# First full version of a cross-attention plus top-2 mixture-of-experts layer in direct Bass: folded LayerNorm, sorted token routing and a rolled expert loop with hand-placed semaphores

A Trainium2 kernel in raw Bass, reviewed for correctness before it was run.

## The reference

~~~python
import numpy as np
import jax
import jax.numpy as jnp
def _softmax(x, axis=-1):
    return jax.nn.softmax(x, axis=axis)
def _gelu(x):
    return jax.nn.gelu(x, approximate=True)
def _silu(x):
    return jax.nn.silu(x)
def _sigmoid(x):
    return jax.nn.sigmoid(x)
def _layernorm(x, axis=-1, eps=1e-05):
    m = jnp.mean(x, axis=axis, keepdims=True)
    v = jnp.var(x, axis=axis, keepdims=True)
    return (x - m) / jnp.sqrt(v + eps)
def _scatter_add(tgt, idx, src, axis=0):
    return tgt.at[idx].add(src)
def _segment_sum(src, seg, n):
    return jax.ops.segment_sum(src, seg, n)
kernel_name = 'mk_xattn_ffn_d1_seqx_r4_502e00'
def setup_inputs(seed: int=0):
    np.random.seed(seed)
    _w = jnp.asarray
    def _rec_inputs():
        import jax
        import jax.numpy as jnp
        _rk = jax.random.key(seed)
        x = 7.22e-05 + 1 * jax.random.normal(jax.random.fold_in(_rk, 1), (2, 1024, 256), jnp.float32)
        _lenS = 1024 - jax.random.randint(jax.random.fold_in(_rk, 7), (2,), 0, max(1, 1024 // 4) + 1, jnp.int32)
        _lenS2 = 154 - jax.random.randint(jax.random.fold_in(_rk, 8), (2,), 0, max(1, 154 // 4) + 1, jnp.int32)
        _ctx_1024P = jax.random.normal(jax.random.fold_in(_rk, 11), (2, 16, 256), jnp.float32)
        _ctx_1024c = jax.random.dirichlet(jax.random.fold_in(_rk, 511), 0.3 * jnp.ones((16,), jnp.float32), (2, 154))
        _ctx_1024t = jnp.einsum('bsk,bkd->bsd', _ctx_1024c, _ctx_1024P)
        _ctx_1024t = _ctx_1024t * jax.lax.rsqrt(jnp.mean(jnp.square(_ctx_1024t)) + 1e-12) * 0.953939
        ctx_1024 = -1.52775e-05 + 0.999936 * (_ctx_1024t + 0.3 * jax.random.normal(jax.random.fold_in(_rk, 611), (2, 154, 256), jnp.float32))
        _validS = jnp.arange(1024)[None, :] < _lenS[:, None]
        _validS2 = jnp.arange(154)[None, :] < _lenS2[:, None]
        _causal = jnp.tril(jnp.ones((1024, 1024), dtype=bool))
        mask_BxSxS2_bk0 = jnp.logical_not(jnp.broadcast_to(_validS2[:, None, :], (2, 1024, 154)))
        return (x, ctx_1024, mask_BxSxS2_bk0)
    x, ctx_1024, mask_BxSxS2_bk0 = _rec_inputs()
    def _L0_xattn_setup():
        import jax, jax.numpy as jnp
        import numpy as np
        B, TQ, TK, D, ATTN = (16, 128, 512, 256, 256)
        key = jax.random.key(seed)
        k1, k2, k3, k4 = jax.random.split(key, 4)
        dec_out = jax.random.normal(k1, (B, TQ, D), dtype=jnp.float32)
        enc_out = jax.random.normal(k2, (B, TK, D), dtype=jnp.float32)
        enc_mask = jax.random.randint(k3, (B, TQ, TK), 0, 2) == 1
        W_attn = jax.random.normal(k4, (ATTN, 2 * D), dtype=jnp.float32) * (np.sqrt(6.0) * np.sqrt(6.0 / (2 * D + ATTN)))
        return {'dec_out': dec_out, 'enc_out': enc_out, 'enc_mask': enc_mask, 'W_attn': W_attn}
    _L0_xattn_all = _L0_xattn_setup()
    _L0_xattn_in = {k: v for k, v in _L0_xattn_all.items() if k in ('W_attn',)}
    del _L0_xattn_all
    def _L0_ffn_setup():
        import jax, jax.numpy as jnp
        import numpy as np
        D = 256
        H = 256
        E = 8
        K = 2
        I = 2 * 256
        ROUTE_SCALE = 1.0
        key = jax.random.key(seed)
        ks = jax.random.split(key, 12)
        s = lambda *sh: 1.0 / np.sqrt(sh[-1])
        return {'x': jax.random.normal(ks[0], (1, 512, D), jnp.float32), 'gate_w': jax.random.normal(ks[1], (E, D), jnp.float32) * s(E, D), 'w1': jax.random.normal(ks[2], (E, H, D), jnp.float32) * s(H, D), 'b1': jax.random.normal(ks[3], (E, H), jnp.float32) * 0.01, 'w2': jax.random.normal(ks[4], (E, D, H), jnp.float32) * s(D, H), 'b2': jax.random.normal(ks[5], (E, D), jnp.float32) * 0.01, 'w3': jax.random.normal(ks[6], (E, H, D), jnp.float32) * s(H, D), 'b3': jax.random.normal(ks[7], (E, H), jnp.float32) * 0.01, 'sw1': jax.random.normal(ks[8], (I, D), jnp.float32) * s(I, D), 'sw2': jax.random.normal(ks[9], (I, D), jnp.float32) * s(I, D), 'sw3': jax.random.normal(ks[10], (D, I), jnp.float32) * s(D, I)}
    _L0_ffn_all = _L0_ffn_setup()
    _L0_ffn_in = {k: v for k, v in _L0_ffn_all.items() if k in ('gate_w', 'w1', 'b1', 'w2', 'b2', 'w3', 'b3', 'sw1', 'sw2', 'sw3')}
    del _L0_ffn_all
    return {'x': x, 'ctx_1024': ctx_1024, 'mask_BxSxS2_bk0': mask_BxSxS2_bk0, 'L0_xattn_W_attn': _L0_xattn_in['W_attn'], 'L0_ffn_gate_w': _L0_ffn_in['gate_w'], 'L0_ffn_w1': _L0_ffn_in['w1'], 'L0_ffn_b1': _L0_ffn_in['b1'], 'L0_ffn_w2': _L0_ffn_in['w2'], 'L0_ffn_b2': _L0_ffn_in['b2'], 'L0_ffn_w3': _L0_ffn_in['w3'], 'L0_ffn_b3': _L0_ffn_in['b3'], 'L0_ffn_sw1': _L0_ffn_in['sw1'], 'L0_ffn_sw2': _L0_ffn_in['sw2'], 'L0_ffn_sw3': _L0_ffn_in['sw3']}
def reference(x, ctx_1024, mask_BxSxS2_bk0, L0_xattn_W_attn, L0_ffn_gate_w, L0_ffn_w1, L0_ffn_b1, L0_ffn_w2, L0_ffn_b2, L0_ffn_w3, L0_ffn_b3, L0_ffn_sw1, L0_ffn_sw2, L0_ffn_sw3):
    import jax
    import jax.numpy as jnp
    def _L0_xattn_ref(dec_out, enc_out, enc_mask, W_attn):
        import jax, jax.numpy as jnp
        import numpy as np
        B, TQ, TK, D, ATTN = (16, 128, 512, 256, 256)
        attn = jnp.einsum('bqd,bkd->bqk', dec_out, enc_out)
        attn = jnp.where(enc_mask, -jnp.inf, attn)
        attn = jax.nn.softmax(attn, axis=2)
        context = jnp.einsum('bqk,bkd->bqd', attn, enc_out)
        cat = jnp.concatenate([context, dec_out], axis=2)
        output = jnp.einsum('bqf,af->bqa', cat, W_attn)
        return output
    def _L0_ffn_ref(x, gate_w, w1, b1, w2, b2, w3, b3, sw1, sw2, sw3):
        import jax, jax.numpy as jnp
        import numpy as np
        D = 256
        H = 256
        E = 8
        K = 2
        I = 2 * 256
        ROUTE_SCALE = 1.0
        B, S, _ = x.shape
        xt = x.reshape(-1, D)
        logits = xt @ gate_w.T
        scores = jax.nn.softmax(logits.astype(jnp.float32), axis=-1)
        top_vals, idx = jax.lax.top_k(scores, K)
        weights = jnp.take_along_axis(scores, idx, axis=1).astype(x.dtype) * ROUTE_SCALE
        xs = xt[:, None, :] * weights[:, :, None]
        y = jnp.zeros_like(xt)
        for e in range(E):
            mask = (idx == e).astype(x.dtype)
            h = jax.nn.silu(jnp.einsum('tkd,hd->tkh', xs, w1[e]) + b1[e])
            x2 = jnp.einsum('tkh,dh->tkd', h, w2[e]) + b2[e]
            x3 = jnp.einsum('tkd,hd->tkh', xs, w3[e]) + b3[e]
            y = y + jnp.sum(x2 * x3 * mask[:, :, None], axis=1)
        z = jax.nn.silu(xt @ sw1.T) * (xt @ sw2.T) @ sw3.T
        return (y + z).reshape(B, S, D)
    x = x + _L0_xattn_ref(_layernorm(x, axis=-1), ctx_1024, mask_BxSxS2_bk0, L0_xattn_W_attn)
    x = x + _L0_ffn_ref(_layernorm(x, axis=-1), L0_ffn_gate_w, L0_ffn_w1, L0_ffn_b1, L0_ffn_w2, L0_ffn_b2, L0_ffn_w3, L0_ffn_b3, L0_ffn_sw1, L0_ffn_sw2, L0_ffn_sw3)
    return x
_drawn_inputs = setup_inputs
def setup_inputs(seed=0):
    import zlib
    import numpy as np
    out = dict(_drawn_inputs(seed))
    spreads = {}
    factors = {'L0_ffn_gate_w': 2.896, 'L0_ffn_b1': 64.0, 'L0_ffn_b2': 37.698, 'L0_ffn_b3': 64.0}
    for name, (base, spread) in spreads.items():
        noise = np.random.default_rng([zlib.crc32(name.encode()), seed]).standard_normal(out[name].shape)
        drawn = base * np.exp(spread * noise) if base else spread * noise
        out[name] = jnp.asarray(drawn.astype(out[name].dtype))
    for name, factor in factors.items():
        out[name] = (out[name] * factor).astype(out[name].dtype)
    return out
~~~

## The kernel

A first version; none has passed the check yet.

The kernel computes the whole layer on one core in fp32. It folds LayerNorm into centred context and weight matrices, applies the output projection to the context before attention, and interleaves attention with the shared FFN through one `ORDER` list that every compute engine follows. Tokens are ranked per expert with triangular and all-ones matmuls, scattered to 128-row slots in DRAM, run through 39 expert slots in a three-deep software pipeline with runtime expert indices, then gathered back and added. SBUF is kept in budget by laying the late-phase buffers over the attention-phase arena.

~~~python
import numpy as np
import concourse.bass as bass
from concourse import mybir
from contextlib import ExitStack
F32 = mybir.dt.float32
BF16 = mybir.dt.bfloat16
I32 = mybir.dt.int32
U8 = mybir.dt.uint8
U32 = mybir.dt.uint32
ALU = mybir.AluOpType
ACT = mybir.ActivationFunctionType
AX = mybir.AxisListType
B, S, KEYS, D = 2, 1024, 154, 256
H, E, TOP, I = 256, 8, 2, 512
P = 128
KD = D // P
TILES = B * S // P
G = 4
GROUPS = TILES // G
GT = G * P
IC = I // P
SLOTS = TOP * TILES + E - 1
U = 3
assert SLOTS % U == 0
XR = 8
GR = 4
EPS = 1e-5
FAR = -1e30
ORDER = [("qk", 0), ("pt", 0), ("pv", 0), ("ht", 0)]
ORDER += [("qk", 1), ("s", 0, 0), ("pt", 1), ("s", 0, 1), ("pv", 1), ("s", 0, 2), ("ht", 1)]
ORDER += [("qk", 2), ("s", 0, 3), ("pt", 2), ("zo", 0), ("pv", 2), ("s", 1, 0), ("ht", 2)]
ORDER += [("qk", 3), ("s", 1, 1), ("pt", 3), ("s", 1, 2), ("pv", 3), ("s", 1, 3), ("ht", 3)]
ORDER += [("choose",), ("zo", 1), ("place",)]
ORDER += [("xs", 0), ("s", 2, 0), ("xs", 1), ("s", 2, 1), ("xs", 2), ("s", 2, 2), ("xs", 3), ("s", 2, 3)]
ORDER += [("xs", 4), ("zo", 2), ("xs", 5), ("xs", 6), ("xs", 7)]
ORDER += [("s", 3, 0), ("s", 3, 1), ("s", 3, 2), ("s", 3, 3), ("zo", 3)]
def build(nc, x_in, xt_in, ctx_in, mask_in, wa_in, wb_in, gate_in, w13_in, b13_in, w2_in, b2_in,
          sw1_in, sw2_in, sw3_in, out, xs_dram, ys_dram):
    stack = ExitStack()
    with stack:
        def sb(name, shape, dt=F32):
            return stack.enter_context(nc.sbuf_tensor(name, shape, dt))
        def ps(name, shape, dt=F32):
            return stack.enter_context(nc.psum_tensor(name, shape, dt))
        def sem(name):
            return stack.enter_context(nc.semaphore(name))
        ident = sb("ident", [P, P])
        before = sb("before", [P, P], BF16)
        ones = sb("ones", [P, P], BF16)
        expert8 = sb("expert8", [P, E])
        slot_no = sb("slot_no", [1, SLOTS])
        half = sb("half", [P, G])
        zeros = sb("zeros", [P, D])
        w13 = sb("w13", [P, E, KD, 2 * H])
        w2 = sb("w2", [P, E, KD, D])
        sw1 = sb("sw1", [P, KD, I])
        sw2 = sb("sw2", [P, KD, I])
        sw3 = sb("sw3", [P, IC, D])
        b13 = sb("b13", [P, E, 2 * H])
        b2 = sb("b2", [P, E, D])
        gate = sb("gate", [P, KD, E])
        waT = sb("waT", [P, KD, D])
        wb = sb("wb", [P, KD, D])
        wbT = sb("wbT", [P, KD, D])
        def views(name, sizes, arena=None):
            n = sum(int(np.prod(shape)) for shape in sizes.values())
            arena = arena if arena is not None else sb(name, [P, n])
            found, at = {}, 0
            for key, shape in sizes.items():
                size = int(np.prod(shape))
                ap = arena[:, at:at + size]
                if len(shape) > 1:
                    names = "abcd"[:len(shape)]
                    ap = ap.rearrange(f"p ({' '.join(names)}) -> p {' '.join(names)}", **dict(zip(names, shape)))
                found[key] = ap
                at += size
            return arena, found
        arena, early = views("arena", {
            "ctx": (B, 2, D), "ctxc": (B, 2, D), "ctxT": (B, KD, 2 * P), "ctxcT": (B, KD, 2 * P), "ew": (B, 2, D),
            "xT": (KD, 2, GT), "masked": (G, KEYS), "expd": (G, KEYS), "prob": (G, 2 * P), "probT": (2, GT)})
        _, late = views("arena", {
            "xs": (XR, D), "xin": (U, D), "xinT": (U, KD, P), "u13": (U, 2 * H), "h1": (U, H), "h1T": (U, KD, P),
            "x2": (U, D), "y": (U, D), "yg": (GR, TOP, D)}, arena)
        ctx, ctxc, ctxT, ctxcT, ew = (early[k] for k in ("ctx", "ctxc", "ctxT", "ctxcT", "ew"))
        xT, masked, expd, prob, probT = (early[k] for k in ("xT", "masked", "expd", "prob", "probT"))
        xs, xin, xinT, u13, h1, h1T, x2, y, yg = late.values()
        x = sb("x", [P, TILES, D])
        mask = sb("mask", [P, TILES, KEYS], U8)
        h = sb("h", [P, TILES, D])
        hT = sb("hT", [P, GROUPS, KD, GT])
        bstat = sb("bstat", [P, 6])
        wstat = sb("wstat", [P, 6, 6])
        wmean = sb("wmean", [P, 6, 2])
        stat = sb("stat", [P, G, 6])
        mean = sb("mean", [P, 2, G, 2])
        vare = sb("vare", [P, 2, G])
        rstd = sb("rstd", [P, 2, G])
        top = sb("top", [P, G])
        nbias = sb("nbias", [P, G])
        total = sb("total", [P, G])
        scaled = sb("scaled", [P, G])
        rinv = sb("rinv", [P, G])
        gated = sb("gated", [P, 2, GT])
        hz = sb("hz", [P, IC, GT])
        logit = sb("logit", [P, TILES, E])
        best = sb("best", [P, TOP, TILES])
        equal = sb("equal", [P, TILES, E])
        number = sb("number", [P, TILES])
        chosen = sb("chosen", [P, TOP, TILES, E])
        rest = sb("rest", [P, TILES, E])
        expl = sb("expl", [P, TILES, E])
        part = sb("part", [P, TILES, E])
        weight = sb("weight", [P, TOP, TILES])
        lsum = sb("lsum", [P, TILES])
        either = sb("either", [P, TILES + 1, E], BF16)
        count = sb("count", [P, E], I32)
        ntile = sb("ntile", [P, E], I32)
        cum = sb("cum", [P, 4, E // 2 + E])
        base = sb("base", [P, E])
        spot = sb("spot", [P, TILES, E])
        place = sb("place", [P, TOP, TILES])
        place_i = sb("place_i", [P, TOP, TILES], U32)
        ended = sb("ended", [1, SLOTS, E])
        owner_f = sb("owner_f", [1, SLOTS])
        owner = sb("owner", [1, SLOTS], I32)
        pA = ps("pA", [P, G, D])
        pT = ps("pT", [P, 2, 512])
        pZ = ps("pZ", [P, 2, 512])
        pO = ps("pO", [P, G, D])
        pU = [pA[:, 0:2, :].rearrange("p a b -> p (a b)"), pA[:, 2:4, :].rearrange("p a b -> p (a b)"), pT[:, 0, :]]
        pXT = pT[:, 1, 0:KD * P]
        pHT = pZ[:, 0, 0:KD * P]
        p2 = [pZ[:, 1, 0:D], pO[:, 0, :], pO[:, 2, :]]
        s_const = sem("s_const")
        s_sel = sem("s_sel")
        s_x = [sem(f"s_xload{g}") for g in range(GROUPS)]
        s_xT = [sem(f"s_xT{g}") for g in range(2)]
        s_ctx = sem("s_ctx")
        s_ctx0 = sem("s_ctx0")
        s_wa = sem("s_wa")
        s_mask = sem("s_mask")
        s_gate = sem("s_gate")
        s_sw = sem("s_sw")
        s_we = sem("s_we")
        s_fill = sem("s_fill")
        s_center = sem("s_center")
        s_prepT = sem("s_prepT")
        s_prepE = sem("s_prepE")
        s_ewT = sem("s_ewT")
        s_ew = sem("s_ew")
        s_var = sem("s_var")
        s_eps = sem("s_eps")
        s_rstd = sem("s_rstd")
        s_qk = sem("s_qk")
        s_masked = sem("s_masked")
        s_nbias = sem("s_nbias")
        s_exp = sem("s_exp")
        s_prob = sem("s_prob")
        s_pt = sem("s_pt")
        s_ptA = sem("s_ptA")
        s_ptD = sem("s_ptD")
        s_pv = sem("s_pv")
        s_x1 = sem("s_x1")
        s_h = sem("s_h")
        s_ht = sem("s_ht")
        s_hTa = sem("s_hTa")
        s_hTd = sem("s_hTd")
        s_lg = sem("s_lg")
        s_logit = sem("s_logit")
        s_z1 = sem("s_z1")
        s_z2 = sem("s_z2")
        s_gated = sem("s_gated")
        s_hz = sem("s_hz")
        s_zo = sem("s_zo")
        s_zadd = sem("s_zadd")
        s_lmax = sem("s_lmax")
        s_expl = sem("s_expl")
        s_either = sem("s_either")
        s_rank = sem("s_rank")
        s_owner = sem("s_owner")
        s_xs = sem("s_xs")
        s_scat = [sem(f"s_scat{i}") for i in range(XR)]
        s_xin = [sem(f"s_xin{i}") for i in range(U)]
        s_xinP = sem("s_xinP")
        s_xinT = sem("s_xinT")
        s_u = sem("s_u")
        s_u13 = sem("s_u13")
        s_h1 = sem("s_h1")
        s_h1P = sem("s_h1P")
        s_h1T = sem("s_h1T")
        s_p2 = sem("s_p2")
        s_x2 = sem("s_x2")
        s_y = sem("s_y")
        s_yout = [sem(f"s_yout{i}") for i in range(U)]
        s_yg = [sem(f"s_yg{i}") for i in range(GR)]
        s_sum = sem("s_sum")
        s_out = sem("s_out")
        s_dve = sem("s_dve")
        xT_v = xt_in.rearrange("(k p) n -> p k n", p=P)
        x_v = x_in.rearrange("(t p) d -> p t d", p=P)
        xs_v = xs_dram.rearrange("(j p) d -> j p d", p=P)
        ys_v = ys_dram.rearrange("(j p) d -> j p d", p=P)
        out_v = out.rearrange("(t p) d -> t p d", p=P)
        block = stack.enter_context(nc.Block())
        @block.sync
        def _(sp):
            def load_group(g):
                if g >= 2:
                    sp.wait_ge(s_pv, g - 1)
                sp.dma_start(xT[:, :, g % 2, :], xT_v[:, :, g * GT:(g + 1) * GT]).then_inc(s_xT[g % 2], 16)
                sp.dma_start(x[:, g * G:(g + 1) * G, :], x_v[:, g * G:(g + 1) * G, :]).then_inc(s_x[g], 16)
            sp.wait_ge(s_ctx0, 1)
            sp.dma_start(ctx[:, :, 0, :], ctx_in[:, 0:P, :].rearrange("b p d -> p b d")).then_inc(s_ctx, 16)
            sp.dma_start(ctx[0:KEYS - P, :, 1, :], ctx_in[:, P:KEYS, :].rearrange("b p d -> p b d")).then_inc(s_ctx, 16)
            load_group(0)
            sp.dma_start(mask[:], mask_in).then_inc(s_mask, 16)
            sp.dma_start(gate[:], gate_in).then_inc(s_gate, 16)
            load_group(1)
            sp.dma_start(sw1[:], sw1_in).then_inc(s_sw, 16)
            sp.dma_start(sw2[:], sw2_in).then_inc(s_sw, 16)
            sp.dma_start(sw3[:], sw3_in).then_inc(s_sw, 16)
            load_group(2)
            load_group(3)
            sp.wait_ge(s_const, 1)
            sp.dma_start(xs_dram.rearrange("(j p) d -> p j d", p=P),
                         zeros[:].rearrange("p (o d) -> p o d", o=1).to_broadcast([P, SLOTS, D])).then_inc(s_fill, 16)
            sp.dma_start(w13[:], w13_in).then_inc(s_we, 16)
            sp.dma_start(w2[:], w2_in).then_inc(s_we, 16)
            sp.dma_start(b13[:], b13_in.to_broadcast([P, E, 2 * H])).then_inc(s_we, 16)
            sp.dma_start(b2[:], b2_in.to_broadcast([P, E, D])).then_inc(s_we, 16)
            for i in range(XR):
                sp.wait_ge(s_scat[i], 16 * (TOP * TILES // XR))
            def load(j, s):
                sp.dma_start(xin[:, s, :], xs_v[j]).then_inc(s_xin[s], 16)
            def store(j, s):
                sp.wait_ge(s_y, j + 1)
                sp.dma_start(ys_v[j], y[:, s, :]).then_inc(s_yout[s], 16)
            for j in range(U):
                load(j, j)
            def tile(j, s, first=False, last=False):
                if not last:
                    sp.wait_ge(s_xinP, j + 1)
                    load(j + U, s)
                if not (first and s < 2):
                    store(j - 2, (s + 1) % U)
            for s in range(U):
                tile(s, s, first=True)
            with sp.Fori(1, SLOTS // U - 1) as n:
                for s in range(U):
                    tile(n * U + s, s)
            for s in range(U):
                tile(SLOTS - U + s, s, last=True)
            store(SLOTS - 2, U - 2)
            store(SLOTS - 1, U - 1)
            for t in range(TILES):
                sp.wait_ge(s_sum, t + 1)
                sp.dma_start(out_v[t], x[:, t, :]).then_inc(s_out, 16)
            sp.wait_ge(s_out, 16 * TILES)
        @block.gpsimd
        def _(pool):
            nc.gpsimd.memset(ctx[:], 0.0).then_inc(s_ctx0, 1)
            nc.gpsimd.memset(ident[:], 0.0).then_inc(s_sel, 1)
            nc.gpsimd.memset(ones[:], 1.0).then_inc(s_sel, 1)
            nc.gpsimd.memset(half[:], -0.5).then_inc(s_sel, 1)
            nc.gpsimd.memset(prob[:], 0.0).then_inc(s_sel, 1)
            nc.gpsimd.memset(either[:], 0.0).then_inc(s_sel, 1)
            nc.gpsimd.memset(cum[:], 0.0).then_inc(s_sel, 1)
            nc.gpsimd.iota(expert8[:], pattern=[[1, E]], base=-E, channel_multiplier=0,
                           allow_small_or_imprecise_dtypes=True).then_inc(s_sel, 1)
            nc.gpsimd.iota(slot_no[:], pattern=[[1, SLOTS]], base=0, channel_multiplier=0,
                           allow_small_or_imprecise_dtypes=True).then_inc(s_sel, 1)
            pool.wait_ge(s_sel, 8)
            nc.gpsimd.affine_select(out=ident[:], in_=ident[:], compare_op=ALU.not_equal, fill=1.0, base=0,
                                    pattern=[[-1, P]], channel_multiplier=1).then_inc(s_sel, 1)
            nc.gpsimd.affine_select(out=before[:], in_=ones[:], compare_op=ALU.is_gt, fill=0.0, base=0,
                                    pattern=[[1, P]], channel_multiplier=-1).then_inc(s_sel, 1)
            nc.gpsimd.memset(zeros[:], 0.0).then_inc(s_const, 1)
            for stage in ORDER:
                if stage[0] in ("qk", "pv"):
                    n = 2 * stage[1] + (stage[0] == "pv")
                    if n == 0:
                        pool.wait_ge(s_sel, 10)
                    pool.wait_ge(s_var, n + 1)
                    nc.gpsimd.tensor_tensor(rstd[:, n % 2, :], vare[:, n % 2, :], half[:], ALU.pow).then_inc(s_rstd, 1)
            pool.wait_ge(s_fill, 16)
            for n in range(TOP * TILES):
                t, k = n // TOP, n % TOP
                pool.wait_ge(s_xs, n + 1)
                nc.gpsimd.indirect_dma_start(
                    out=xs_dram, out_offset=bass.IndirectOffsetOnAxis(ap=place_i[:, k, t:t + 1], axis=0),
                    in_=xs[:, n % XR, :], in_offset=None).then_inc(s_scat[n % XR], 16)
            for s in range(U):
                pool.wait_ge(s_yout[s], 16 * (SLOTS // U))
            for t in range(TILES):
                if t >= GR:
                    pool.wait_ge(s_sum, t - GR + 1)
                for k in range(TOP):
                    nc.gpsimd.indirect_dma_start(
                        out=yg[:, t % GR, k, :], out_offset=None, in_=ys_dram,
                        in_offset=bass.IndirectOffsetOnAxis(ap=place_i[:, k, t:t + 1], axis=0)
                    ).then_inc(s_yg[t % GR], 16)
        @block.scalar
        def _(act):
            act.dma_start(waT[:], wa_in).then_inc(s_wa, 16)
            act.dma_start(wb[:], wb_in).then_inc(s_wa, 16)
            for n, (dst, bank) in enumerate([(ctxT[:, 0], 0), (ctxT[:, 1], 1), (ctxcT[:, 0], 0), (ctxcT[:, 1], 1), (wbT[:], 0)]):
                act.wait_ge(s_prepT, n + 1)
                nc.scalar.activation(dst.rearrange("p k n -> p (k n)"), pT[:, bank, :], ACT.Copy).then_inc(s_prepE, 1)
            for b in range(B):
                act.wait_ge(s_ewT, b + 1)
                nc.scalar.activation(ew[:, b].rearrange("p k n -> p (k n)"), pZ[:, b, :], ACT.Copy).then_inc(s_ew, 1)
            n_s = 0
            for stage in ORDER:
                name, g = stage[0], stage[1] if len(stage) > 1 else None
                if name == "qk":
                    act.wait_ge(s_nbias, g + 1)
                    if g:
                        act.wait_ge(s_prob, g)
                    for i in range(G):
                        nc.scalar.activation(expd[:, i, :], masked[:, i, :], ACT.Exp, bias=nbias[:, i:i + 1],
                                             scale=rstd[:, 0, i:i + 1], accum_out=total[:, i:i + 1]).then_inc(s_exp, 1)
                if name == "pt":
                    act.wait_ge(s_pt, g + 1)
                    if g:
                        act.wait_ge(s_pv, g)
                    nc.scalar.activation(probT[:, 0, :], pT[:, 0, :], ACT.Copy).then_inc(s_ptA, 1)
                if name == "ht":
                    act.wait_ge(s_ht, g + 1)
                    nc.scalar.activation(hT[:, g, 0, :], pT[:, 0, :], ACT.Copy).then_inc(s_hTa, 1)
                if name == "s":
                    act.wait_ge(s_z1, n_s + 1)
                    if n_s >= 2:
                        act.wait_ge(s_hz, n_s - 1)
                    nc.scalar.activation(gated[:, n_s % 2, :], pZ[:, 0, :], ACT.Silu).then_inc(s_gated, 1)
                    n_s += 1
                if name == "choose":
                    act.wait_ge(s_lmax, 1)
                    nc.scalar.activation(expl[:], part[:], ACT.Exp).then_inc(s_expl, 1)
            def xin_copy(j, s):
                act.wait_ge(s_xinP, j + 1)
                nc.scalar.activation(xinT[:, s].rearrange("p k n -> p (k n)"), pXT, ACT.Copy).then_inc(s_xinT, 1)
            xin_copy(0, 0)
            xin_copy(1, 1)
            def tile(j, s, more):
                if more:
                    xin_copy(j + 2, (s + 2) % U)
                act.wait_ge(s_u13, j + 1)
                nc.scalar.activation(h1[:, s, :], u13[:, s, 0:H], ACT.Silu).then_inc(s_h1, 1)
            with act.Fori(0, SLOTS // U - 1) as n:
                for s in range(U):
                    tile(n * U + s, s, True)
            for s in range(U):
                tile(SLOTS - U + s, s, s < U - 2)
        @block.tensor
        def _(pe):
            pe.wait_ge(s_sel, 10)
            pe.wait_ge(s_ctx, 32)
            def turn(dst, src):
                return nc.tensor.transpose(dst, src, ident[:])
            for n, (src, bank) in enumerate([(ctx[:, 0], 0), (ctx[:, 1], 1), (ctxc[:, 0], 0), (ctxc[:, 1], 1), (wb, 0)]):
                if n >= 2:
                    pe.wait_ge(s_prepE, n - 1)
                    pe.wait_ge(s_center, min(n - 1, 3))
                for k in range(KD):
                    for c in range(2):
                        last = turn(pT[:, bank, (2 * k + c) * P:(2 * k + c + 1) * P], src[:, c, k * P:(k + 1) * P])
                last.then_inc(s_prepT, 1)
            pe.wait_ge(s_wa, 32)
            for b in range(B):
                for c in range(2):
                    for k in range(KD):
                        last = nc.tensor.matmul(pZ[:, b, c * D:(c + 1) * D], ctxT[:, b, k, c * P:(c + 1) * P], waT[:, k, :],
                                                start=(k == 0), stop=(k == KD - 1))
                last.then_inc(s_ewT, 1)
            pe.wait_ge(s_prepE, 5)
            pe.wait_ge(s_ew, 2)
            n_s = n_z = 0
            for stage in ORDER:
                name, g = stage[0], stage[1] if len(stage) > 1 else None
                b = g // (GROUPS // B) if g is not None else None
                if name == "qk":
                    pe.wait_ge(s_xT[g % 2], 16 * (g // 2 + 1))
                    if g:
                        pe.wait_ge(s_x1, g)
                    for i in range(G):
                        for k in range(KD):
                            last = nc.tensor.matmul(pA[:, i, 0:KEYS], xT[:, k, g % 2, i * P:(i + 1) * P],
                                                    ctxcT[:, b, k, 0:KEYS], start=(k == 0), stop=(k == KD - 1))
                    last.then_inc(s_qk, 1)
                if name == "pt":
                    pe.wait_ge(s_prob, g + 1)
                    if g:
                        pe.wait_ge(s_logit, g)
                    for c in range(2):
                        for i in range(G):
                            last = turn(pT[:, c, i * P:(i + 1) * P], prob[:, i, c * P:(c + 1) * P])
                    last.then_inc(s_pt, 1)
                if name == "pv":
                    pe.wait_ge(s_ptA, g + 1)
                    pe.wait_ge(s_ptD, g + 1)
                    for i in range(G):
                        cols = slice(i * P, (i + 1) * P)
                        for k in range(KD):
                            nc.tensor.matmul(pA[:, i, :], xT[:, k, g % 2, cols], wbT[:, k, :], start=(k == 0), stop=False)
                        for c in range(2):
                            last = nc.tensor.matmul(pA[:, i, :], probT[:, c, cols], ew[:, b, c, :], start=False, stop=(c == 1))
                    last.then_inc(s_pv, 1)
                if name == "ht":
                    pe.wait_ge(s_h, g + 1)
                    for k in range(KD):
                        for i in range(G):
                            last = turn(pT[:, k, i * P:(i + 1) * P], h[:, g * G + i, k * P:(k + 1) * P])
                    last.then_inc(s_ht, 1)
                    pe.wait_ge(s_hTa, g + 1)
                    pe.wait_ge(s_hTd, g + 1)
                    if g == 0:
                        pe.wait_ge(s_gate, 16)
                    for i in range(G):
                        for k in range(KD):
                            last = nc.tensor.matmul(pT[:, 0, i * E:(i + 1) * E], hT[:, g, k, i * P:(i + 1) * P], gate[:, k, :],
                                                    start=(k == 0), stop=(k == KD - 1))
                    last.then_inc(s_lg, 1)
                if name == "s":
                    c = stage[2]
                    if n_s == 0:
                        pe.wait_ge(s_sw, 48)
                    else:
                        pe.wait_ge(s_gated, n_s)
                    for k in range(KD):
                        last = nc.tensor.matmul(pZ[:, 0, :], sw1[:, k, c * P:(c + 1) * P], hT[:, g, k, :],
                                                start=(k == 0), stop=(k == KD - 1))
                    last.then_inc(s_z1, 1)
                    if n_s:
                        pe.wait_ge(s_hz, n_s)
                    for k in range(KD):
                        last = nc.tensor.matmul(pZ[:, 1, :], sw2[:, k, c * P:(c + 1) * P], hT[:, g, k, :],
                                                start=(k == 0), stop=(k == KD - 1))
                    last.then_inc(s_z2, 1)
                    n_s += 1
                if name == "zo":
                    pe.wait_ge(s_hz, n_s)
                    if n_z:
                        pe.wait_ge(s_zadd, n_z)
                    for i in range(G):
                        for c in range(IC):
                            last = nc.tensor.matmul(pO[:, i, :], hz[:, c, i * P:(i + 1) * P], sw3[:, c, :],
                                                    start=(c == 0), stop=(c == IC - 1))
                    last.then_inc(s_zo, 1)
                    n_z += 1
                if name == "place":
                    pe.wait_ge(s_either, 1)
                    cols = (TILES + 1) * E
                    nc.tensor.matmul(pT[:, 0, 0:cols], before[:], either[:].rearrange("p t e -> p (t e)"), start=True, stop=False)
                    for d in range(1, TILES + 1):
                        last = nc.tensor.matmul(pT[:, 0, d * E:cols], ones[:],
                                                either[:, 0:TILES + 1 - d, :].rearrange("p t e -> p (t e)"),
                                                start=False, stop=(d == TILES))
                    last.then_inc(s_rank, 1)
            pe.wait_ge(s_we, 64)
            pe.wait_ge(s_owner, 1)
            pe.wait_ge(s_zadd, GROUPS)
            def owner_of(j):
                return pe.value_load(owner[0:1, bass.ds(j, 1)], min_val=0, max_val=E - 1)
            def turn_in(j, s, n):
                pe.wait_ge(s_xin[s], n)
                if not isinstance(j, int) or j > 0:
                    pe.wait_ge(s_xinT, j)
                for k in range(KD):
                    last = turn(pXT[:, k * P:(k + 1) * P], xin[:, s, k * P:(k + 1) * P])
                last.then_inc(s_xinP, 1)
            def inner(j, s, old):
                e = owner_of(j)
                pe.wait_ge(s_xinT, j + 1)
                if old:
                    pe.wait_ge(s_u13, j + 1 - U)
                for k in range(KD):
                    last = nc.tensor.matmul(pU[s], xinT[:, s, k, :], w13[:, bass.ds(e, 1), k, :], start=(k == 0), stop=(k == KD - 1))
                last.then_inc(s_u, 1)
            def turn_h1(j, s, old):
                pe.wait_ge(s_h1, j + 1)
                if old:
                    pe.wait_ge(s_h1T, j)
                for k in range(KD):
                    last = turn(pHT[:, k * P:(k + 1) * P], h1[:, s, k * P:(k + 1) * P])
                last.then_inc(s_h1P, 1)
            def outer(j, s, old):
                e = owner_of(j)
                pe.wait_ge(s_h1T, j + 1)
                if old:
                    pe.wait_ge(s_x2, j + 2 - U)
                for k in range(KD):
                    last = nc.tensor.matmul(p2[s], h1T[:, s, k, :], w2[:, bass.ds(e, 1), k, :], start=(k == 0), stop=(k == KD - 1))
                last.then_inc(s_p2, 1)
            turn_in(0, 0, 16)
            turn_in(1, 1, 16)
            def tile(j, s, n, first=False, last=False):
                inner(j, s, not first)
                if not (first and s == 0):
                    turn_h1(j - 1, (s + 2) % U, not (first and s == 1))
                if not (last and s >= 1):
                    turn_in(j + 2, (s + 2) % U, 16 * (n + 1 + (s + 2) // U))
                if not (first and s < 2):
                    outer(j - 2, (s + 1) % U, not first)
            for s in range(U):
                tile(s, s, 0, first=True)
            with pe.Fori(1, SLOTS // U - 1) as n:
                for s in range(U):
                    tile(n * U + s, s, n)
            for s in range(U):
                tile(SLOTS - U + s, s, SLOTS // U - 1, last=True)
            turn_h1(SLOTS - 1, U - 1, True)
            outer(SLOTS - 2, U - 2, True)
            outer(SLOTS - 1, U - 1, True)
        @block.vector
        def _(dve):
            chain = [0]
            def link(ins):
                chain[0] += 1
                ins.then_inc(s_dve, 1)
                dve.wait_ge(s_dve, chain[0])
            V = nc.vector
            dve.wait_ge(s_ctx, 32)
            for n in range(4):
                link(V.bn_stats(wstat[:, n, :], ctx[:, n // 2, n % 2, :]))
            for n in range(4):
                link(V.bn_aggr(wmean[:, n, :], wstat[:, n, :]))
            for n in range(4):
                ins = V.tensor_scalar(ctxc[:, n // 2, n % 2, :], ctx[:, n // 2, n % 2, :], wmean[:, n, 0:1], None, ALU.subtract)
                if n % 2:
                    ins.then_inc(s_center, 1)
            dve.wait_ge(s_wa, 32)
            for n in range(KD):
                link(V.bn_stats(wstat[:, 4 + n, :], wb[:, n, :]))
            for n in range(KD):
                link(V.bn_aggr(wmean[:, 4 + n, :], wstat[:, 4 + n, :]))
            for n in range(KD):
                ins = V.tensor_scalar(wb[:, n, :], wb[:, n, :], wmean[:, 4 + n, 0:1], None, ALU.subtract)
            ins.then_inc(s_center, 1)
            dve.wait_ge(s_sel, 10)
            def variances(g, which):
                for i in range(G):
                    ins = V.bn_stats(stat[:, i, :], x[:, g * G + i, :])
                link(ins)
                for i in range(G):
                    ins = V.bn_aggr(mean[:, which, i, :], stat[:, i, :])
                link(ins)
                V.tensor_scalar(vare[:, which, :], mean[:, which, :, 1], EPS, None, ALU.add).then_inc(s_var, 1)
            n_s = n_z = n_x = 0
            for stage in ORDER:
                name, g = stage[0], stage[1] if len(stage) > 1 else None
                if name == "qk":
                    dve.wait_ge(s_x[g], 16)
                    variances(g, 0)
                    dve.wait_ge(s_qk, g + 1)
                    if g == 0:
                        dve.wait_ge(s_mask, 16)
                    else:
                        dve.wait_ge(s_exp, G * g)
                    link(V.scalar_tensor_tensor(masked[:], mask[:, g * G:(g + 1) * G, :], FAR, pA[:, :, 0:KEYS], ALU.mult, ALU.add))
                    link(V.tensor_reduce(top[:], masked[:], AX.X, ALU.max))
                    dve.wait_ge(s_rstd, 2 * g + 1)
                    V.scalar_tensor_tensor(nbias[:], top[:], -1.0, rstd[:, 0, :], ALU.mult, ALU.mult).then_inc(s_nbias, 1)
                    dve.wait_ge(s_exp, G * (g + 1))
                    link(V.tensor_tensor(scaled[:], total[:], rstd[:, 0, :], ALU.mult))
                    link(V.reciprocal(rinv[:], scaled[:]))
                    if g:
                        dve.wait_ge(s_pt, g)
                    for i in range(G):
                        ins = V.tensor_scalar(prob[:, i, 0:KEYS], expd[:, i, :], rinv[:, i:i + 1], None, ALU.mult)
                    ins.then_inc(s_prob, 1)
                if name == "pt":
                    dve.wait_ge(s_pt, g + 1)
                    if g:
                        dve.wait_ge(s_pv, g)
                    V.tensor_copy(probT[:, 1, :], pT[:, 1, :]).then_inc(s_ptD, 1)
                if name == "pv":
                    dve.wait_ge(s_pv, g + 1)
                    for i in range(G):
                        t = g * G + i
                        ins = V.scalar_tensor_tensor(x[:, t, :], pA[:, i, :], rstd[:, 0, i:i + 1], x[:, t, :], ALU.mult, ALU.add)
                    ins.then_inc(s_x1, 1)
                    dve.wait_ge(s_x1, g + 1)
                    variances(g, 1)
                    dve.wait_ge(s_rstd, 2 * g + 2)
                    for i in range(G):
                        t = g * G + i
                        ins = V.tensor_scalar(h[:, t, :], x[:, t, :], mean[:, 1, i, 0:1], rstd[:, 1, i:i + 1], ALU.subtract, ALU.mult)
                    ins.then_inc(s_h, 1)
                if name == "ht":
                    dve.wait_ge(s_ht, g + 1)
                    V.tensor_copy(hT[:, g, 1, :], pT[:, 1, :]).then_inc(s_hTd, 1)
                    dve.wait_ge(s_lg, g + 1)
                    V.tensor_copy(logit[:, g * G:(g + 1) * G, :].rearrange("p t e -> p (t e)"), pT[:, 0, 0:G * E]).then_inc(s_logit, 1)
                if name == "s":
                    c = stage[2]
                    dve.wait_ge(s_z2, n_s + 1)
                    dve.wait_ge(s_gated, n_s + 1)
                    if c == 0 and n_z:
                        dve.wait_ge(s_zo, n_z)
                    V.tensor_tensor(hz[:, c, :], gated[:, n_s % 2, :], pZ[:, 1, :], ALU.mult).then_inc(s_hz, 1)
                    n_s += 1
                if name == "zo":
                    dve.wait_ge(s_zo, n_z + 1)
                    for i in range(0, G, 2):
                        t = g * G + i
                        ins = V.tensor_tensor(x[:, t:t + 2, :], pO[:, i:i + 2, :], x[:, t:t + 2, :], ALU.add)
                    ins.then_inc(s_zadd, 1)
                    n_z += 1
                if name == "choose":
                    def spread(ap):
                        return ap.rearrange("p (t o) -> p t o", o=1).to_broadcast([P, TILES, E])
                    numbers = expert8[:].rearrange("p (o e) -> p o e", o=1).to_broadcast([P, TILES, E])
                    def pick(k, src):
                        link(V.tensor_reduce(best[:, k, :], src, AX.X, ALU.max))
                        link(V.tensor_tensor(equal[:], src, spread(best[:, k, :]), ALU.is_equal))
                        link(V.tensor_tensor(equal[:], equal[:], numbers, ALU.mult))
                        link(V.tensor_reduce(number[:], equal[:], AX.X, ALU.min))
                        link(V.tensor_tensor(chosen[:, k], numbers, spread(number[:]), ALU.is_equal))
                    dve.wait_ge(s_logit, GROUPS)
                    pick(0, logit[:])
                    link(V.scalar_tensor_tensor(rest[:], chosen[:, 0], FAR, logit[:], ALU.mult, ALU.add))
                    pick(1, rest[:])
                    V.tensor_tensor(either[:, 0:TILES, :], chosen[:, 0], chosen[:, 1], ALU.add).then_inc(s_either, 1)
                    V.tensor_tensor(part[:], logit[:], spread(best[:, 0, :]), ALU.subtract).then_inc(s_lmax, 1)
                    dve.wait_ge(s_expl, 1)
                    link(V.tensor_reduce(lsum[:], expl[:], AX.X, ALU.add))
                    link(V.reciprocal(weight[:, 0, :], lsum[:]))
                    link(V.tensor_tensor(rest[:], expl[:], chosen[:, 1], ALU.mult))
                    link(V.tensor_reduce(lsum[:], rest[:], AX.X, ALU.add))
                    link(V.tensor_tensor(weight[:, 1, :], lsum[:], weight[:, 0, :], ALU.mult))
                if name == "place":
                    dve.wait_ge(s_rank, 1)
                    ranks = pT[:, 0, 0:TILES * E].rearrange("p (t e) -> p t e", e=E)
                    link(V.tensor_scalar(count[:], pT[:, 0, TILES * E:(TILES + 1) * E], float(P - 1), None, ALU.add))
                    link(V.tensor_scalar(ntile[:], count[:], P.bit_length() - 1, None, ALU.logical_shift_right))
                    lo = E // 2
                    link(V.tensor_copy(cum[:, 0, lo:], ntile[:]))
                    for n, d in enumerate((1, 2, 4)):
                        link(V.tensor_tensor(cum[:, n + 1, lo:], cum[:, n, lo:], cum[:, n, lo - d:lo - d + E], ALU.add))
                    link(V.tensor_tensor(base[:], cum[:, 3, lo:], cum[:, 0, lo:], ALU.subtract))
                    link(V.scalar_tensor_tensor(spot[:], base[:].rearrange("p (o e) -> p o e", o=1).to_broadcast([P, TILES, E]),
                                                float(P), ranks, ALU.mult, ALU.add))
                    for k in range(TOP):
                        link(V.tensor_tensor(rest[:], spot[:], chosen[:, k], ALU.mult))
                        link(V.tensor_reduce(place[:, k, :], rest[:], AX.X, ALU.add))
                    link(V.tensor_copy(place_i[:], place[:]))
                    link(V.tensor_tensor(ended[:], cum[0:1, 3, lo:].rearrange("p (o e) -> p o e", o=1).to_broadcast([1, SLOTS, E]),
                                         slot_no[:].rearrange("p (j o) -> p j o", o=1).to_broadcast([1, SLOTS, E]), ALU.is_le))
                    link(V.tensor_reduce(owner_f[:], ended[:], AX.X, ALU.add))
                    V.tensor_scalar(owner[:], owner_f[:], float(E - 1), None, ALU.min).then_inc(s_owner, 1)
                if name == "xs":
                    for n in range(4 * g, 4 * g + 4):
                        t, k = n // TOP, n % TOP
                        if n >= XR:
                            dve.wait_ge(s_scat[n % XR], 16 * (n // XR))
                        V.tensor_scalar(xs[:, n % XR, :], h[:, t, :], weight[:, k, t:t + 1], None, ALU.mult).then_inc(s_xs, 1)
            dve.wait_ge(s_we, 64)
            dve.wait_ge(s_owner, 1)
            def owner_of(j):
                return dve.value_load(owner[0:1, bass.ds(j, 1)], min_val=0, max_val=E - 1)
            def add_b13(j, s, old):
                e = owner_of(j)
                dve.wait_ge(s_u, j + 1)
                if old:
                    dve.wait_ge(s_h1, j + 1 - U)
                    dve.wait_ge(s_y, j + 1 - U)
                V.tensor_tensor(u13[:, s, :], pU[s], b13[:, bass.ds(e, 1), :].rearrange("p o n -> p (o n)"), ALU.add).then_inc(s_u13, 1)
            def h1_copy(j, s):
                dve.wait_ge(s_h1P, j + 1)
                V.tensor_copy(h1T[:, s].rearrange("p k n -> p (k n)"), pHT).then_inc(s_h1T, 1)
            def result(j, s, n):
                e = owner_of(j)
                dve.wait_ge(s_p2, j + 1)
                V.tensor_tensor(x2[:, s, :], p2[s], b2[:, bass.ds(e, 1), :].rearrange("p o n -> p (o n)"), ALU.add).then_inc(s_x2, 1)
                if not isinstance(n, int) or n > 0:
                    dve.wait_ge(s_yout[s], 16 * n)
                dve.wait_ge(s_x2, j + 1)
                V.tensor_tensor(y[:, s, :], x2[:, s, :], u13[:, s, H:2 * H], ALU.mult).then_inc(s_y, 1)
            def tile(j, s, n, first=False):
                add_b13(j, s, not first)
                if not (first and s == 0):
                    h1_copy(j - 1, (s + 2) % U)
                if not (first and s < 2):
                    result(j - 2, (s + 1) % U, n if s == 2 else n - 1)
            for s in range(U):
                tile(s, s, 0, first=True)
            with dve.Fori(1, SLOTS // U) as n:
                for s in range(U):
                    tile(n * U + s, s, n)
            h1_copy(SLOTS - 1, U - 1)
            result(SLOTS - 2, U - 2, SLOTS // U - 1)
            result(SLOTS - 1, U - 1, SLOTS // U - 1)
            for t in range(TILES):
                dve.wait_ge(s_yg[t % GR], 16 * TOP * (t // GR + 1))
                link(V.tensor_tensor(x[:, t, :], x[:, t, :], yg[:, t % GR, 0, :], ALU.add))
                V.tensor_tensor(x[:, t, :], x[:, t, :], yg[:, t % GR, 1, :], ALU.add).then_inc(s_sum, 1)
def kernel(x, ctx_1024, mask_BxSxS2_bk0, L0_xattn_W_attn, L0_ffn_gate_w, L0_ffn_w1, L0_ffn_b1, L0_ffn_w2, L0_ffn_b2,
           L0_ffn_w3, L0_ffn_b3, L0_ffn_sw1, L0_ffn_sw2, L0_ffn_sw3):
    import concourse.bacc as bacc
    from concourse.bass_utils import run_bass_kernel_spmd
    def chunks(w):
        w = np.asarray(w)
        w = w.reshape(*w.shape[:-2], w.shape[-2] // P, P, w.shape[-1])
        return np.ascontiguousarray(np.moveaxis(w, -2, 0))
    def T(w):
        return np.swapaxes(np.asarray(w), -1, -2)
    flat = np.asarray(x).reshape(B * S, D)
    arrays = {
        "x": flat,
        "xt": T(flat),
        "ctx": ctx_1024,
        "mask": np.moveaxis(np.asarray(mask_BxSxS2_bk0).reshape(TILES, P, KEYS), 1, 0),
        "wa": chunks(T(L0_xattn_W_attn)[:D]),
        "wb": chunks(np.asarray(L0_xattn_W_attn)[:, D:]),
        "gate": chunks(T(L0_ffn_gate_w)),
        "w13": chunks(np.concatenate([T(L0_ffn_w1), T(L0_ffn_w3)], axis=-1)),
        "b13": np.concatenate([np.asarray(L0_ffn_b1), np.asarray(L0_ffn_b3)], axis=-1)[None],
        "w2": chunks(T(L0_ffn_w2)),
        "b2": np.asarray(L0_ffn_b2)[None],
        "sw1": chunks(T(L0_ffn_sw1)),
        "sw2": chunks(T(L0_ffn_sw2)),
        "sw3": chunks(T(L0_ffn_sw3)),
    }
    nc = bacc.Bacc("TRN2", target_bir_lowering=False, num_devices=1)
    args, given = [], {}
    for name, a in arrays.items():
        a = np.ascontiguousarray(a)
        given[f"in_{name}"] = a
        args.append(nc.dram_tensor(f"in_{name}", a.shape, mybir.dt.from_np(a.dtype), kind="ExternalInput").ap())
    out = nc.dram_tensor("out", (B * S, D), F32, kind="ExternalOutput").ap()
    xs_dram = nc.dram_tensor("xs_sorted", (SLOTS * P, D), F32, kind="Internal").ap()
    ys_dram = nc.dram_tensor("ys_sorted", (SLOTS * P, D), F32, kind="Internal").ap()
    build(nc, *args, out, xs_dram, ys_dram)
    r = run_bass_kernel_spmd(nc, [given], core_ids=[0])
    return r.results[0]["out"].reshape(B, S, D)
~~~

## The check

The check is the build for the chip, then a run in the instruction-level simulator with its race detector on. The run must end, and the outputs must be finite and agree with the reference within bounds. The ways it can end:

A. it passes
B. a data race: two accesses to the same memory (SBUF, PSUM or DRAM) that nothing orders, a PSUM bank conflict among them
C. a semaphore race: a wait that different increments can meet, or an increment or clear that is not ordered with a wait and can change what the wait sees
D. deadlock or hang: instructions wait on each other for ever, whether the build finds the cycle, the simulator stops, or the run times out
E. NaN or inf turns up in an output or on the way
F. wrong values: finite, but they differ from the reference by more than the check allows
G. a read of memory that was never written or still holds another tile's data, or an access out of bounds
H. the build refuses the kernel: no space, an operand or instruction that the hardware rules do not allow, or a check of the builder such as low-precision accumulation
I. the chip stops the program with an error

## The review, before the run

**Space.** The SBUF tensors sum to about 207.5 kB per partition, roughly 207.7 kB with padding. The SBUF page of the Trainium skill gives about 208 KiB (212,992 bytes) usable, so it fits narrowly. The late arena needs 10,240 floats against 10,448 early. PSUM is four two-bank tensors, exactly eight banks.

**PSUM banks, attention phase.**
- `pA`: `qk` waits `s_x1, g`. `pv` follows `s_ptA`/`s_ptD`, hence `s_prob`, hence DVE's read of the scores.
- `pT`: ACT drains bank 0 and DVE bank 1. `pt` waits `s_logit, g`, and the gate matmul waits `s_hTa` and `s_hTd`. `place` follows `s_either`, which comes after the last logit copy.
- `pZ`: bank 0 is guarded by `s_gated`, bank 1 by `s_hz`.
- `pO`: guarded by `s_zadd`.

**PSUM banks, expert phase.** `pU`, `pXT`, `pHT` and `p2` occupy eight different banks. Reuse is guarded by `s_u13`, `s_xinT`, `s_h1T` and `s_x2`. `j + 2 - U` is one stricter than needed, and DVE has passed that result two tiles earlier, so it cannot block.

**Expert loop counts.**
- SP preloads 0–2. Its first three tiles load 3–5, and the loop over j=3..35 loads 6–38.
- Stores are 0, then 1–33, 34–36, 37 and 38, so each `s_yout` reaches 13×16=208, the value Pool waits for.
- PE's wait `16 * (n + 1 + (s + 2) // U)` gives 16 for slot 2 and 32 for load 3, as required.
- DVE's `n if s == 2 else n - 1` matches the stores already issued on that slot. The tail waits 12×16 after stores 1,4,…,34 and 2,5,…,35.
- ACT copies 0, 1, 2–37 and 38.
- PE's `turn_in(j+2)` needs copy j+1, which ACT makes before `h1(j-1)`. No cycle appears.

**DMA semaphores.** Joint waits use the full total: 32, 48, 64, and both gathers of `s_yg`. Reused semaphores (`s_xT`, `s_scat`, `s_xin`, `s_yout`) get their next DMA only after the earlier completion was consumed.

**Same-engine DVE hazards.** Statistics and routing chains use `link`. `x` is re-read after `dve.wait_ge(s_x1, g + 1)`, `y` after `s_x2`. The final adds follow `s_zadd` through PE's wait and `s_u`.

**Arena reuse.** `xs` overwrites `ctx`/`ctxc` after `s_rank`, which follows every PE read of them. `xin` waits for all scatters. `u13`, `h1` and `yg` are ordered behind PE, ACT or the stores by the same chains.

**Uninitialised data.** Context rows past 26 of the second chunk, `prob` columns 154–255, tile 16 of `either` and the `cum` padding are zeroed. `xs_dram` is filled before scattering, and all 39 `ys` slots are written.

**Routing.** Worst case is floor((4096+8·127)/128)=39 slots. `before[p,j]` is 1 for j>p, an exclusive rank, and block t adds earlier tile totals. `expert8` runs −8..−1, so `min` selects the lowest index on ties. Unused slots get owner 7.

**Numerics.** Centring `ctx` and `wb` gives the LayerNorm products exactly in algebra. `prob` carries 1/rstd, and the residual multiplies by rstd. Masked exponents go to zero without NaN. A near tie could flip an expert, but matmul operands are fp32 apart from exact 0/1 counts.

**Doubts.**
1. `w13[:, bass.ds(e, 1), k, :]` is [128,1,512] against a [128,512] output, while DVE's bias slices are flattened first. If the builder compares shapes rather than element counts, it refuses.
2. Boolean mask dtype through `from_np`, and `xs_v[j]` with a runtime index, rest on builder support.
3. In `place`, columns 0–127 never see a stopping matmul. The PSUM page says `last_mm` has no effect and partial sums may be read, so values are right unless the simulator is stricter.
4. Up to eight scatters into `xs_dram` are in flight. Rows are unique, so they race only under a whole-tensor view.

Least trust: the runtime-indexed expert operands in `inner` and `outer`.

A 0.61, B 0.07, C 0.03, D 0.03, E 0.01, F 0.06, G 0.03, H 0.14, I 0.02.

Forecast: A.

## The result

The version passed the check.

## Why

The version passed. No earlier try and no run with a part left out is shown. The explanation is therefore read from the code, and every slip below is not run.

**Expert pipeline, `y` against its store.** In DVE's tile at j = 3n + s, `result` handles j − 2. For s = 2 that is 3n, with n earlier stores on its slot. For s = 0 and s = 1, n − 1 stores came before. This matches `n if s == 2 else n - 1`. With plain `n` at s = 0, the wait on `s_yout[s]` would stand ahead of the multiply that raises `s_y`. SP's `store` of that result stands behind `sp.wait_ge(s_y, j + 1)`. DVE would wait for a store that waits for DVE.

**PSUM in the expert loop.** `p2 = [pZ[:, 1, 0:D], pO[:, 0, :], pO[:, 2, :]]` puts the three outputs in three banks. `outer(j)` waits `s_x2` to j − 1, so DVE may still be reading the output of slot j − 1. With `pO[:, 1, :]` in the last place, PE could write the bank that DVE reads, in other columns. The PSUM page of the Trainium skill counts that as a collision.

**Attention buffers passed between DVE, ACT and Pool.**
- `expd` and `total` are rewritten only after `act.wait_ge(s_prob, g)`.
- `masked` and `nbias` are rewritten after DVE has waited `s_exp` to `G * g`.
- `prob` waits `s_pt`, and both halves of `probT` wait `s_pv`.
- `gated` has two buffers and waits `s_hz, n_s - 1`.
- `hz` waits `s_zo` at `c == 0`.
- Pool rewrites `rstd` only after `s_var`, which DVE raises after its own earlier reads; ACT's reads are covered by DVE's wait on `s_exp`.

The `s_prob` wait is not the sole guard of `expd`: ACT also waits `s_nbias` to g + 1, and DVE raises that after it has scaled group g − 1 and, at `pt`, waited for the `s_pt` that follows it.

**Shared arena.** `xs` fills exactly the 2,048 floats of `ctx` and `ctxc`, and DVE writes it after `s_rank`. `xinT`, `u13`, `h1` and `h1T` are first written behind PE's expert-phase instructions, which follow all its attention reads. `yg` is filled after every `s_yout` has reached 16 × 13 = 208.

**DRAM.** Scatters follow `pool.wait_ge(s_fill, 16)`. Slot loads follow the full count on all eight `s_scat`, and gathers follow all 39 stores.

**Routing.** The slot count cannot exceed floor((4096 + 8·127)/128) = 39, which is `SLOTS`. The rank products use 0 and 1 in bf16 with fp32 sums, so they are exact. `cum` is zeroed, so its shifted reads add zeros below the first expert. With 36 slots (the assert on `SLOTS % U` wants a multiple of three), a split that needs 37 or more would index past `xs_dram`.

**The forecast's doubts.** The build accepted the `[128, 1, 512]` weight view, the mask dtype and the runtime slot index. The simulator accepted scatters that may be in flight together and the read of rank columns never written by a matmul with `stop=True`.

**Not settled.** The pass does not say why those forms were accepted, in particular whether the detector compares the scatters by row or has an order between them. It also does not show how far the values lie from the bounds, how many of the 39 slots this draw used, or how close any token came to a routing tie.

## On a chip

A simulator pass leaves open how close the outputs come to the bounds on the chip. The ScalarE page of the Trainium skill measures Exp as inside its budget but far from fp32-exact and gives no measured error for Silu. That the `place` sums may be read without a stopping matmul rests on the PSUM page, where `last_mm` has no observable effect on hardware. That the semaphores hold under real DMA timing rests on the code's waits for full counts, and no chip run is shown.

## The review in hindsight

The forecast was right. The deciding step was counting loads, stores and waits over all 39 slots, including DVE's `n if s == 2 else n - 1` and the final 13×16=208. Checking that the expert phase uses eight different banks, together with the reuse wait on each, closed the PSUM conflict as well.

It left some ground unwalked. The attention buffers `masked`, `expd`, `total`, `nbias`, `prob`, `probT`, `gated`, `hz` and `rstd` are not listed, though the reuse of each is ordered by a wait. They turn out to be ordered, but the review did not show it.

One line is loose: "`y` after `s_x2`" should say that `x2` is re-read after `s_x2`, since `y` is the result of that multiply.

The largest doubt, the `[128,1,512]` operand in `inner`, was a fair question about the builder that the code alone could not answer. The run answered it.

## What to carry to other kernels

In a rolled pipeline with slots, write out for each slot how many earlier uses exist at each position in the trip, and compare that with the wait, including the peeled first and last trips. When PSUM is cut into pieces, count banks rather than columns, because the PSUM page makes two engines in one bank and quadrant at the same time collide whatever columns they touch. When late buffers lie over early ones, work out the offsets and name, for each overlap, the wait that follows the last early access, read or write, on every engine.
